# A change to a kernel

A Trainium2 kernel in raw Bass. Each change is traced through the code before it is run; then its result is given, and at the end why.

## The inputs

From the reference program:

~~~python
kernel_name = 'mk_cond_seq_d1_seqx_r4_90f3f4'
~~~

The reference program's inputs, by name, type and shape:

~~~text
x: float32 [8, 256, 256]
cond_1024: float32 [8, 256]
mask_BxS_bf1: bool [8, 256]
L0_cond_wq: float32 [256, 256]
L0_cond_bq: float32 [256]
L0_cond_wk: float32 [256, 256]
L0_cond_bk: float32 [256]
L0_cond_wv: float32 [256, 256]
L0_cond_bv: float32 [256]
L0_cond_wo: float32 [256, 256]
L0_cond_bo: float32 [256]
L0_cond_ln1_g: float32 [256]
L0_cond_ln1_b: float32 [256]
L0_cond_ada1_w: float32 [256, 512]
L0_cond_ada1_b: float32 [512]
L0_cond_ln2_g: float32 [256]
L0_cond_ln2_b: float32 [256]
L0_cond_ada2_w: float32 [256, 512]
L0_cond_ada2_b: float32 [512]
L0_cond_ff_w1: float32 [256, 1024]
L0_cond_ff_b1: float32 [1024]
L0_cond_ff_w2: float32 [1024, 256]
L0_cond_ff_b2: float32 [256]
~~~

## The kernel

This version passes the check below. Parts that the changes do not touch are left out, as marked.

~~~python
from contextlib import ExitStack
import concourse.bass as bass
from concourse import mybir
ALU = mybir.AluOpType
ACT = mybir.ActivationFunctionType
F32 = mybir.dt.float32
F32R = mybir.dt.float32r
U8 = mybir.dt.uint8
AX_X = mybir.AxisListType.X
P = 128
B, S, H, NH = 8, 256, 256, 16
HD = H // NH
ROT = HD // 2
FF = 4 * H
CC = H // P
TT = S // P
FC = FF // P
EPS = 1e-5
SCALE = float(HD) ** -0.5
MASKED = 1e30
G4 = 4
CHUNKS = 2 * NH // 2
SLOTS = 2 * NH // G4
HALF = NH // 2
ROW_MASK = 3 * HD
ROWS_A = ROW_MASK + 1
ROW_MAX = ROWS_A
ROWS_B = ROW_MAX + 2
W_QK, W_V = 0, CC * 2 * H
W_O = W_V + CC * H
W_1 = W_O + CC * H
W_2 = W_1 + CC * FF
W_ALL = W_2 + FC * H
W_CHUNK = 1024
VECS = {}
# ... lines 36 to 40 left out
N_VEC = _at
PARTS = ((0, 0), (1, 0), (0, 1))
def block_kernel(nc, x_d, condT_d, mask_row_d, mask_col_d, weights_d, ada_d, vecs_d, rope_d,
                 bo_d, bff2_d, ident_d, out_d):
    ctx = ExitStack()
    with ctx:
        def sb(name, shape, dt=F32):
            return ctx.enter_context(nc.sbuf_tensor(name, shape, dt))
        def ps(name, shape):
            return ctx.enter_context(nc.psum_tensor(name, shape, F32))
        def sem(name):
            return ctx.enter_context(nc.semaphore(name))
        x_sb = sb("x_sb", [P, B * TT, H])
# ... lines 54 to 56 left out
        rope = sb("rope", [P, 2, S])
        ident = sb("ident", [P, P])
        bo_bc = sb("bo_bc", [P, H])
        bff2_bc = sb("bff2_bc", [P, H])
# ... lines 61 to 74 left out
        qk32 = sb("qk32", [P, 4, S])
        h32 = qk32[:, 0:CC, :]
        rcos = sb("rcos", [P, 4, S])
        rsin = sb("rsin", [P, 4, S])
        parts = sb("parts", [P, 2, 2, 2, S], F32R)
# ... lines 80 to 91 left out
        aT32 = sb("aT32", [P, CC, S])
        a_s = sb("a_s", [P, 2, CC, S], F32R)
# ... lines 94 to 98 left out
        scratch = nc.dram_tensor("scratch", [2, 2, 2, 2, P, S], F32, kind="Internal").ap()
        mask_dram = nc.dram_tensor("mask_dram", [B, S], F32, kind="Internal").ap()
        BT = 4
        NBLK = B * TT // BT
        TB = BT * P
        h2s = qs[:, :, :, :].rearrange("p a h s -> p (a h s)").rearrange(
            "p (t l c n) -> p t l c n", t=NBLK, l=2, c=CC)
        mlp_room = ks[:, :, :, :].rearrange("p a h s -> p (a h s)")
        AHEAD = 4
        gs = mlp_room[:, 0:AHEAD * 2 * TB].rearrange("p (f l n) -> p f l n", f=AHEAD, l=2)
        h2_32 = rcos[:, :, :].rearrange("p a s -> p (a s)").rearrange("p (c n) -> p c n", c=CC)
# ... lines 110 to 113 left out
        xn2 = v_all[:, 0:BT // TT, :, :].rearrange("p a t c -> p (a t) c")
        ps_y = ps_m2[:, :, :].rearrange("p a (i c) -> p (a i) c", i=2)
        cond_in, x_in, small_in, ada_in = sem("cond_in"), sem("x_in"), sem("small_in"), sem("ada_in")
# ... lines 117 to 120 left out
            sem("mask_ready"), sem("mask_out"), sem("mod_ready"), sem("mod_added"), sem("aff_half"), sem("aff_ready"))
        norm_step, xn_ready, xn_turned, h_copied, h_hi, h_lo = (
            sem("norm_step"), sem("xn_ready"), sem("xn_turned"), sem("h_copied"), sem("h_hi"), sem("h_lo"))
        bo_added = sem("bo_added")
        qk_ready, qk_copied, v_ready, v_copied, v_ones_ready = (
            sem("qk_ready"), sem("qk_copied"), sem("v_ready"), sem("v_copied"), sem("v_ones_ready"))
        cos_done, sin_done, even_rotated, odd_rotated, qk_hi, qk_lo, qk_lo_odd = (
            sem("cos_done"), sem("sin_done"), sem("even_rotated"), sem("odd_rotated"), sem("qk_hi"), sem("qk_lo"),
            sem("qk_lo_odd"))
        scratch_written = sem("scratch_written")
        stack_in = [sem("stack_in0"), sem("stack_in1")]
        maxrow_in = [sem("maxrow_in0"), sem("maxrow_in1")]
        max_scores, max_taken, max_hi, max_lo, max_turned, max_copied = (
            sem("max_scores"), sem("max_taken"), sem("max_hi"), sem("max_lo"), sem("max_turned"), sem("max_copied"))
        scores_ready, exp_done, pv_done, o_copied, o_turned = (
            sem("scores_ready"), sem("exp_done"), sem("pv_done"), sem("o_copied"), sem("o_turned"))
        den_done, o_normed, on_turned, a_copied, a_hi, a_lo, attn_ready, attn_added = (
            sem("den_done"), sem("o_normed"), sem("on_turned"), sem("a_copied"), sem("a_hi"), sem("a_lo"),
            sem("attn_ready"), sem("attn_added"))
        var_ready, rstd_ready, n2_step, xn2_ready, xn2_turned, h2_copied, h2_hi, h2_lo, bff2_added = (
            sem("var_ready"), sem("rstd_ready"), sem("n2_step"), sem("xn2_ready"), sem("xn2_turned"), sem("h2_copied"), sem("h2_hi"), sem("h2_lo"),
            sem("bff2_added"))
        f_ready, g_done, g_hi, g_lo, ff2_done, y_ready, y_added, out_written = (
            sem("f_ready"), sem("g_done"), sem("g_hi"), sem("g_lo"), sem("ff2_done"), sem("y_ready"), sem("y_added"),
            [sem("out_written0"), sem("out_written1")])
        def wait(eng, s, value):
            if not isinstance(value, int) or value > 0:
                eng.wait_ge(s, value)
        def lead(eng, *counts):
            for count in counts:
                if not isinstance(count, int):
                    eng.compute_val(count)
            eng.wait_ge(stacks_set, 1)
        def has(seq):
            return not isinstance(seq, int) or 0 <= seq < B
        def at(j, *which):
            return isinstance(j, int) and j in which
        def steps(eng, step):
            for j in range(-3, 1):
                step(j, j % 2)
            with eng.Fori(0, (B - 4) // 2) as i:
                step(2 * i + 1, 1)
                step(2 * i + 2, 0)
            for j in range(B - 3, B + 1):
                step(j, j % 2)
        def vec(name, k=0):
            col = VECS[name][0] + k
            return vecs[:, col:col + 1]
        EARLY = 100
        MISC = [
# ... lines 171 to 181 left out
        BANK = {name: n % 2 for n, (_, name, *_) in enumerate(MISC)}
        def wait_bank(pe, j, index):
            n, jj = index - 2, j
            for _ in range(2 * len(MISC)):
                if n < 0:
                    n, jj = n + len(MISC), jj - 1
                _, _, off, s, per, which = MISC[n]
                if has(jj + off):
                    pe.wait_ge(s, (jj + off) * per + which)
                    return
                n -= 2
            pe.wait_ge(mod_added, 2)
        block = ctx.enter_context(nc.Block())
        @block.sync
        def _(sp):
# ... lines 197 to 209 left out
            def load_stack(par, mask, half):
                heads = slice(half * HALF, (half + 1) * HALF)
                for t, k, rows in ((qs, 0, ((0, 0, 2), (2, 0, 1))), (ks, 1, ((0, 0, 1), (1, 0, 2)))):
                    src = scratch[par, k].rearrange("l e (i h) s -> (l e i) h s", h=NH)
                    for to, frm, n in rows:
                        sp.dma_start(t[to * HD:(to + n) * HD, par, heads, :].bitcast(F32),
                                     src[frm * HD:(frm + n) * HD, heads, :]).then_inc(stack_in[half], 16)
                sp.dma_start(ks[ROW_MASK:ROW_MASK + 1, par, heads, :].bitcast(F32),
                             mask.unsqueeze(1).to_broadcast([1, HALF, S])).then_inc(stack_in[half], 16)
            def load_max(par, turned, half):
                lead(sp, turned)
                sp.wait_ge(max_copied, turned)
                for l in range(2):
                    sp.dma_start(qs[ROW_MAX + l:ROW_MAX + l + 1, par, half * HALF:(half + 1) * HALF, :]
                                 .bitcast(F32),
                                 mT[l * HALF:(l + 1) * HALF, half, :].bitcast(F32)
                                 ).then_inc(maxrow_in[half], 16)
            def step(j, par):
                if has(j):
                    load_max(par, 2 * j + 2, 1)
                if has(j + 1):
                    if has(j - 1):
                        lead(sp, CHUNKS * j)
                        sp.wait_ge(scores_ready, CHUNKS * j)
                    else:
                        sp.wait_ge(stacks_set, 1)
                        sp.wait_ge(mask_out, 16)
                        sp.wait_ge(scratch_written, 16 * (j + 2))
                    load_stack(1 - par, mask_dram[bass.ds(j + 1, 1), :], 1)
                if has(j + 2):
                    lead(sp, j + 3)
                    sp.wait_ge(qk_lo_odd, j + 3)
                    sp.wait_ge(qk_lo, j + 3)
                    sp.wait_ge(qk_hi, j + 3)
                    if has(j):
                        lead(sp, 80 * (j + 1))
                        sp.wait_ge(stack_in[0], 80 * (j + 1))
                        sp.wait_ge(stack_in[1], 80 * (j + 1))
                    sp.dma_start(scratch[par].rearrange("k l e p s -> p (k l e) s"),
                                 parts[:, :, :, :, :].rearrange("p k l e s -> p (k l e) s").bitcast(F32)
                                 ).then_inc(scratch_written, 16)
                    lead(sp, 16 * (j + 3))
                    sp.wait_ge(scratch_written, 16 * (j + 3))
                    if has(j):
                        lead(sp, CHUNKS * j + CHUNKS // 2)
                        sp.wait_ge(scores_ready, CHUNKS * j + CHUNKS // 2)
                    else:
                        sp.wait_ge(stacks_set, 1)
                        sp.wait_ge(mask_out, 16)
                    load_stack(par, mask_dram[bass.ds(j + 2, 1), :], 0)
                if has(j + 1):
                    load_max(1 - par, 2 * j + 3, 0)
# ... lines 262 to 265 left out
                    sp.dma_start(out_d[2 * t + b].rearrange("(t p) c -> p t c", p=P),
                                 y_sb[:, b * TT:(b + 1) * TT, :]).then_inc(out_written[b], 16)
            for b in range(2):
                sp.wait_ge(out_written[b], 16 * NBLK)
        @block.gpsimd
        def _(pool):
            pool.memset(qs[0:64, :, :, :].bitcast(F32), 1.0)
            pool.memset(ks[0:64, :, :, :].bitcast(F32), -1.0).then_inc(stacks_set, 1)
            pool.memset(v_ones[:], 0.0).then_inc(v_ones_set, 1)
            pool.memset(minus_half[:], -0.5).then_inc(half_set, 1)
            def split_weights(n):
                cols = slice(n * W_CHUNK, (n + 1) * W_CHUNK)
                pool.wait_ge(w_in, 16 * (n - 1))
                pool.tensor_copy(wts[:, 0, cols], stage[:]).then_inc(w_hi, 1)
                pool.wait_ge(w_hi, n - 1)
                pool.tensor_tensor(wts[:, 1, cols], stage[:], wts[:, 0, cols].bitcast(F32),
                                   ALU.subtract).then_inc(w_split, 1)
            def inverse_deviation(n, count):
                pool.wait_ge(var_ready, count)
                pool.tensor_tensor(rstd[:, 0:n], var_eps[:, 0:n], minus_half[:, 0:n],
                                   ALU.pow).then_inc(rstd_ready, 1)
            def step(j, par):
                if has(j + 3):
                    if at(j, -3):
                        pool.wait_ge(half_set, 1)
                    else:
                        pool.wait_ge(xn_ready, j + 3)
                    inverse_deviation(TT, j + 4)
                if has(j + 2):
                    pool.wait_ge(qk_hi, j + 3)
                    pool.tensor_tensor(parts[:, :, 1, 1, :], rcos[:, 2:4, :],
                                       parts[:, :, 0, 1, :].bitcast(F32), ALU.subtract).then_inc(qk_lo_odd, 1)
                if has(j + 3):
                    pool.wait_ge(xn_ready, j + 4)
                    if at(j, -3):
                        pool.wait_ge(small_in, 16 * 7)
                    rows = x_sb[:, bass.ds((j + 3) * TT, TT), :]
                    pool.tensor_tensor(rows, rows, bo_bc[:].unsqueeze(1).to_broadcast([P, TT, H]),
                                       ALU.add).then_inc(bo_added, 1)
                if at(j, -3, -2, -1, 0):
                    split_weights(2 + j + 3)
                if has(j + 3):
                    pool.wait_ge(qk_copied, 2 * (j + 4))
                    wait(pool, even_rotated, j + 3)
                    pool.tensor_tensor(rsin[:], qk32[:],
                                       rope[:, 1:2, :].to_broadcast([P, 4, S]),
                                       ALU.mult).then_inc(sin_done, 1)
                    pool.wait_ge(sin_done, j + 4)
                    pool.wait_ge(cos_done, j + 4)
                    pool.tensor_tensor(rcos[:, 2:4, :], rcos[:, 2:4, :], rsin[:, 0:2, :],
                                       ALU.add).then_inc(odd_rotated, 1)
                if has(j + 1):
                    if at(j, -1):
                        pool.wait_ge(v_ones_set, 1)
                    pool.wait_ge(mask_ready, 2)
                    pool.wait_ge(v_copied, j + 2)
                    wait(pool, pv_done, SLOTS * j)
                    seq = v_all[:, bass.ds((j + 1) % 4, 1), :, :].rearrange("p a t c -> p (a t) c")
                    pool.tensor_copy(v_ones[:, 1 - par, :, :, 0:HD],
                                     seq.rearrange("p t (h d) -> p t h d", d=HD))
                    m = mask_col[:, bass.ds((j + 1) * TT, TT)]
                    pool.tensor_copy(v_ones[:, 1 - par, :, :, HD:HD + 1],
                                     m.unsqueeze(2).unsqueeze(3).to_broadcast([P, TT, NH, 1])
                                     ).then_inc(v_ones_ready, 1)
            steps(pool, step)
            for t in range(NBLK):
                wait(pool, xn2_ready, t)
                inverse_deviation(BT, B + t + 1)
                pool.wait_ge(xn2_ready, t + 1)
                rows = x_sb[:, t * BT:(t + 1) * BT, :]
                pool.tensor_tensor(rows, rows, bff2_bc[:].unsqueeze(1).to_broadcast([P, BT, H]),
                                   ALU.add).then_inc(bff2_added, 1)
                pool.wait_ge(h2_copied, t + 1)
                pool.wait_ge(scores_ready, CHUNKS * (B if t >= NBLK // 2 else B - 1))
                pool.tensor_copy(h2s[:, t, 0, :, :], h2_32).then_inc(h2_hi, 1)
                pool.wait_ge(h2_hi, t + 1)
                pool.tensor_tensor(h2s[:, t, 1, :, :], h2_32, h2s[:, t, 0, :, :].bitcast(F32),
                                   ALU.subtract).then_inc(h2_lo, 1)
        @block.scalar
        def _(act):
            act.dma_start(x_sb[:, 0:TT, :], x_d[0].rearrange("(t p) c -> p t c", p=P)).then_inc(x_in, 16)
            act.dma_start(stage[:], weights_d[:, 0:W_CHUNK]).then_inc(w_first_in, 16)
            act.dma_start(qk32[:, :, :].rearrange("p a s -> p (a s)"),
                          weights_d[:, W_CHUNK:2 * W_CHUNK]).then_inc(w_first_in, 16)
            def copy_max(seq, half):
                act.wait_ge(max_turned, 2 * seq + half + 1)
                wait(act, maxrow_in[half], 32 * seq)
                act.activation(mT[:, half, :], ps_m2[0:2 * HALF, BANK[f"max{half}"], 0:S], ACT.Copy).then_inc(max_copied, 1)
            def load_weights(n):
                if n == 2:
                    act.wait_ge(w_first, 2)
                else:
                    act.wait_ge(w_split, n - 2)
                act.dma_start(stage[:], weights_d[:, n * W_CHUNK:(n + 1) * W_CHUNK]).then_inc(w_in, 16)
            def copy_out(seq, g):
                act.wait_ge(pv_done, SLOTS * seq + 2 * g + 2)
                wait(act, o_turned, 2 * seq + g // 2)
                act.activation(oT[:, g, :], ps_o[:, 0:S], ACT.Copy).then_inc(o_copied, 1)
            def step(j, par):
                if at(j, -3, -2, -1, 0):
                    load_weights(2 + j + 3)
                for s in range(SLOTS):
# ... lines 368 to 414 left out
                    if s in (4, 5) and has(j + 3):
# ... lines 416 to 419 left out
                        for k in range(2):
                            op = act.activation(qk32[:, 2 * e + k, :], ps_m2[:, BANK[("qk_even", "qk_odd")[e]], k * S:(k + 1) * S],
                                                ACT.Identity, bias=vec("bqk", 2 * e + k))
                        op.then_inc(qk_copied, 1)
                    if s == 7 and has(j + 3):
                        act.wait_ge(v_ready, j + 4)
                        wait(act, v_ones_ready, j)
                        if at(j, -3):
                            act.wait_ge(mask_ready, 2)
# ... lines 429 to 434 left out
                    if s == 5 and at(j, B - 1):
                        copy_norm2(0)
            def copy_norm2(t):
                act.wait_ge(xn2_turned, t + 1)
                if t == 0:
                    act.wait_ge(qk_lo, B)
                    act.wait_ge(qk_lo_odd, B)
                else:
                    act.wait_ge(h2_lo, t)
                for c in range(CC):
                    for b in range(2):
                        op = act.activation(h2_32[:, c, b * S:(b + 1) * S],
                                            ps_t[:, c, b * S:(b + 1) * S], ACT.Identity,
                                            scale=aff[:, 1, 0, c, bass.ds(2 * t + b, 1)],
                                            bias=aff[:, 1, 1, c, bass.ds(2 * t + b, 1)])
                op.then_inc(h2_copied, 1)
            def gelu(n):
                f = n % FC
                act.wait_ge(f_ready, n + 1)
                wait(act, g_lo, n - 1)
                act.activation(g32[:, n % 2, :], ps_f[:, n % 3, :], ACT.Gelu,
                               bias=vec("ff_b1", f)).then_inc(g_done, 1)
                wait(act, ff2_done, n - AHEAD + 1)
                act.activation(gs[:, n % AHEAD, 0, :], ps_f[:, n % 3, :], ACT.Gelu,
                               bias=vec("ff_b1", f)).then_inc(g_hi, 1)
            steps(act, step)
            for n in range(NBLK * FC):
                gelu(n)
                if n % FC == 4 and n // FC + 1 < NBLK:
                    copy_norm2(n // FC + 1)
        @block.vector
        def _(dve):
            dve.sem_inc(a_lo, 1)
            dve.wait_ge(small_in, 16 * 7)
            dve.tensor_copy(mask_col[:], mask_u8[:]).then_inc(mask_ready, 1)
            dve.tensor_scalar(mask_row[:], mrow_u8[:], -1.0, MASKED, ALU.add, ALU.mult).then_inc(mask_ready, 1)
            dve.wait_ge(w_first_in, 32)
            first = (stage[:], qk32[:, :, :].rearrange("p a s -> p (a s)"))
            for n in range(2):
                dve.tensor_copy(wts[:, 0, n * W_CHUNK:(n + 1) * W_CHUNK], first[n]).then_inc(w_first_hi, 1)
            for n in range(2):
                cols = slice(n * W_CHUNK, (n + 1) * W_CHUNK)
                dve.wait_ge(w_first_hi, n + 1)
                dve.tensor_tensor(wts[:, 1, cols], first[n], wts[:, 0, cols].bitcast(F32),
                                  ALU.subtract).then_inc(w_first, 1)
            for n in range(2):
                dve.wait_ge(mod_ready, 1)
# ... lines 482 to 496 left out
            def norm_stats(seq_tile, n, step_sem, count, rstd_before):
                for t in range(n):
                    op = dve.bn_stats(stats[:, t, :], x_sb[:, bass.ds(seq_tile + t, 1), :].rearrange(
                        "p a c -> p (a c)"))
                op.then_inc(step_sem, 1)
                lead(dve)
                dve.wait_ge(step_sem, count + 1)
                for t in range(n):
                    op = dve.bn_aggr(mv[:, t, :], stats[:, t, :])
                op.then_inc(step_sem, 1)
                dve.wait_ge(step_sem, count + 2)
                wait(dve, rstd_ready, rstd_before)
                dve.tensor_scalar(var_eps[:, 0:n], mv[:, 0:n, 1:2].rearrange("p n a -> p (n a)"),
                                  EPS, None, ALU.add).then_inc(var_ready, 1)
            def norm_rows(rows, seq_tile, n, rstd_count, ready):
                dve.wait_ge(rstd_ready, rstd_count)
                for t in range(n):
                    op = dve.tensor_scalar(rows[:, t, :], x_sb[:, bass.ds(seq_tile + t, 1), :].rearrange(
                        "p a c -> p (a c)"), mv[:, t, 0:1], rstd[:, t:t + 1], ALU.subtract, ALU.mult)
                op.then_inc(ready, 1)
            def split_max(seq, half):
                dve.wait_ge(max_taken, NH * seq + HALF * (half + 1))
                wait(dve, max_turned, 2 * (seq - 1) + half + 1)
                dve.tensor_copy(mparts[:, half, :, 0, :].bitcast(F32R), m32[:, half, :, :]).then_inc(max_hi, 1)
                dve.wait_ge(max_hi, 2 * seq + half + 1)
                dve.tensor_tensor(mparts[:, half, :, 1, :], m32[:, half, :, :], mparts[:, half, :, 0, :],
                                  ALU.subtract).then_inc(max_lo, 1)
            def normalise(seq, pair):
                bank = ps_m2[:, BANK[f"o{pair}"], :]
                dve.wait_ge(o_turned, 2 * seq + pair + 2)
                dve.reciprocal(rden[:], bank.rearrange("p (n d) -> p n d", d=2 * HD)[:, :, HD:HD + 1]
                               .rearrange("p n a -> p (n a)")).then_inc(den_done, 1)
                dve.wait_ge(den_done, 2 * seq + pair + 1)
                wait(dve, on_turned, seq + 1)
                num = bank.rearrange("p (g t j d) -> p g t j d", g=2, t=TT, j=G4)
                den = rden[:].rearrange("p (g t j) -> p g t j", g=2, t=TT)
                for t in range(TT):
                    op = dve.tensor_tensor(
                        o_n[:, t, pair * P:(pair + 1) * P].rearrange("p (g j d) -> p g j d", g=2, j=G4),
                        num[:, :, t, :, 0:HD],
                        den[:, :, t, :].unsqueeze(3).to_broadcast([P, 2, G4, HD]), ALU.mult)
                op.then_inc(o_normed, 1)
            def step(j, par):
                if has(j + 3):
                    if isinstance(j, int) and j + 3 < 1:
                        dve.wait_ge(x_in, 16 * B)
                    norm_stats((j + 3) * TT, TT, norm_step, 2 * (j + 3), j + 3)
                for s in range(SLOTS):
                    if has(j + 1):
                        for h in (2 * s, 2 * s + 1):
                            dve.wait_ge(max_scores, NH * (j + 1) + h + 1)
                            if h % HALF == 0:
                                wait(dve, max_lo, 2 * j + h // HALF + 1)
                            dve.tensor_reduce(
                                m32[:, h // HALF, :, h % HALF:h % HALF + 1].rearrange("p t a -> p (t a)"),
                                ps_max[:, h % 2, :].rearrange("p (t n) -> p t n", t=TT),
                                AX_X, ALU.max).then_inc(max_taken, 1)
                    if s == 0 and has(j + 3):
                        wait(dve, xn_turned, j + 3)
                        norm_rows(xn, (j + 3) * TT, TT, j + 4, xn_ready)
                    if s == 1 and at(j, B - 1):
                        norm_stats(0, BT, n2_step, 0, B)
                    if s == 2 and at(j, B - 1):
                        dve.wait_ge(v_ones_ready, B)
                        norm_rows(xn2, 0, BT, B + 1, xn2_ready)
                    if s == 1 and has(j - 1):
                        normalise(j - 1, 1)
                    if s == 0 and has(j + 2):
                        dve.wait_ge(sin_done, j + 3)
                        dve.wait_ge(cos_done, j + 3)
                        dve.tensor_tensor(rcos[:, 0:2, :], rcos[:, 0:2, :], rsin[:, 2:4, :],
                                          ALU.subtract).then_inc(even_rotated, 1)
                    if s == 1 and has(j + 2):
                        dve.wait_ge(qk_hi, j + 3)
                        dve.wait_ge(even_rotated, j + 3)
                        dve.tensor_tensor(parts[:, :, 1, 0, :], rcos[:, 0:2, :],
                                          parts[:, :, 0, 0, :].bitcast(F32), ALU.subtract).then_inc(qk_lo, 1)
                    if s == 3 and has(j + 3):
                        dve.wait_ge(h_hi, j + 4)
                        dve.tensor_tensor(hs[:, 1, :, :], h32, hs[:, 0, :, :].bitcast(F32),
                                          ALU.subtract).then_inc(h_lo, 1)
                    if s == 4 and has(j - 1):
                        dve.wait_ge(a_hi, j)
                        dve.tensor_tensor(a_s[:, 1, :, :], aT32[:], a_s[:, 0, :, :].bitcast(F32),
                                          ALU.subtract).then_inc(a_lo, 1)
                    if s == 3 and has(j + 1):
                        split_max(j + 1, 0)
                    if s == 6 and has(j - 1):
                        dve.wait_ge(attn_ready, j + 1)
                        dve.wait_ge(bo_added, j)
                        rows = x_sb[:, bass.ds((j - 1) * TT, TT), :]
                        dve.tensor_tensor(rows, ps_m2[:, BANK["proj_o"], :].rearrange("p (t c) -> p t c", t=TT), rows,
                                          ALU.add).then_inc(attn_added, 1)
                    if s == 5 and has(j):
                        normalise(j, 0)
                    if s == 6 and has(j + 3):
                        dve.wait_ge(qk_copied, 2 * (j + 4))
                        wait(dve, qk_lo, j + 3)
                        wait(dve, qk_lo_odd, j + 3)
                        dve.tensor_tensor(rcos[:], qk32[:], rope[:, 0:1, :].to_broadcast([P, 4, S]),
                                          ALU.mult).then_inc(cos_done, 1)
                    if s == 7 and has(j + 1):
                        split_max(j + 1, 1)
            steps(dve, step)
            def add_residual(t):
                for b in range(2):
                    if b == 0:
                        dve.wait_ge(y_ready, t + 1)
                    else:
                        dve.wait_ge(ff2_done, (t + 1) * FC)
                    dve.wait_ge(bff2_added, t + 1)
                    wait(dve, out_written[b], 16 * t)
                    dve.tensor_tensor(y_sb[:, b * TT:(b + 1) * TT, :], ps_y[:, b * TT:(b + 1) * TT, :],
                                      x_sb[:, t * BT + b * TT:t * BT + (b + 1) * TT, :],
                                      ALU.add).then_inc(y_added, 1)
            for n in range(NBLK * FC):
                t, f = n // FC, n % FC
                dve.wait_ge(g_done, n + 1)
                dve.wait_ge(g_hi, n + 1)
                dve.tensor_tensor(gs[:, n % AHEAD, 1, :], g32[:, n % 2, :],
                                  gs[:, n % AHEAD, 0, :].bitcast(F32), ALU.subtract).then_inc(g_lo, 1)
                if f == 3 and t > 0:
                    add_residual(t - 1)
                if t + 1 < NBLK:
                    if f == 0:
                        if t == 0:
                            dve.wait_ge(attn_added, 4)
                        norm_stats((t + 1) * BT, BT, n2_step, 2 * (t + 1), B + t + 1)
                    if f == 1:
                        dve.wait_ge(xn2_turned, t + 1)
                        norm_rows(xn2, (t + 1) * BT, BT, B + t + 2, xn2_ready)
            add_residual(NBLK - 1)
        @block.tensor
        def _(pe):
            for free in (o_turned, on_turned, attn_ready):
                pe.sem_inc(free, 1)
            pe.wait_ge(cond_in, 16)
# ... lines 634 to 644 left out
            def w(l, col, n):
                return wts[:, l, col:col + n]
            def score_max(seq, par, h):
                if h % HALF == 0:
                    pe.wait_ge(stack_in[h // HALF], 80 * (seq + 1))
                wait(pe, max_taken, NH * seq + h - 1)
                for t in range(TT):
                    op = pe.matmul(ps_max[:, h % 2, t * S:(t + 1) * S],
                                   qs[0:ROWS_A, par, h, t * P:(t + 1) * P], ks[0:ROWS_A, par, h, :],
                                   start=True, stop=True)
                op.then_inc(max_scores, 1)
            def score_exp(seq, par, s):
                g, kt = s // 2, s % 2
                if s % (SLOTS // 2) == 0:
                    pe.wait_ge(maxrow_in[s // (SLOTS // 2)], 32 * (seq + 1))
                for c in (2 * s, 2 * s + 1):
                    wait(pe, exp_done, CHUNKS * seq + (c - 2 if c >= 3 else {0: 0, 1: -2, 2: -1}[c]))
                    for i in range(2):
                        h = g * G4 + 2 * (c % 2) + i
                        op = pe.matmul(ps_sc[:, c % 3, i, :], ks[0:ROWS_B, par, h, kt * P:(kt + 1) * P],
                                       qs[0:ROWS_B, par, h, :], start=True, stop=True)
                    op.then_inc(scores_ready, 1)
            def times_v(seq, par, s):
                g, kt = s // 2, s % 2
                if s == 0:
                    pe.wait_ge(v_ones_ready, seq + 1)
                pe.wait_ge(exp_done, CHUNKS * seq + 2 * s + 2)
                if kt == 0:
                    wait(pe, o_copied, NH // G4 * seq + g)
                for i in range(G4):
                    op = pe.matmul(ps_o[i * 32:(i + 1) * 32, 0:S], v_ones[:, par, kt, g * G4 + i, :],
                                   pT[:, s % 2, i, :], start=(kt == 0), stop=(kt == TT - 1))
                op.then_inc(pv_done, 1)
            def turn_max(seq, half):
                pe.wait_ge(max_lo, 2 * seq + half + 1)
                for t in range(TT):
                    op = pe.transpose(ps_m2[0:2 * HALF, BANK[f"max{half}"], t * P:(t + 1) * P],
                                      mparts[:, half, t, :, :].rearrange("p l h -> p (l h)"), ident[:])
                op.then_inc(max_turned, 1)
            def turn_out(seq, pair):
                pe.wait_ge(o_copied, NH // G4 * seq + 2 * pair + 2)
                for g in range(2):
                    for t in range(TT):
                        col = (g * TT + t) * P
                        op = pe.transpose(ps_m2[:, BANK[f"o{pair}"], col:col + P], oT[:, 2 * pair + g, t * P:(t + 1) * P], ident[:])
                op.then_inc(o_turned, 1)
            def turn_rows(src, name, done):
                for c in range(CC):
                    for t in range(TT):
                        op = pe.transpose(ps_m2[:, BANK[name], c * S + t * P:c * S + (t + 1) * P],
                                          src[:, t, c * P:(c + 1) * P], ident[:])
                op.then_inc(done, 1)
            def rows_times(acts, col, name, done):
                for t in range(TT):
                    for n, (lw, la) in enumerate(PARTS):
                        for c in range(CC):
                            op = pe.matmul(ps_m2[:, BANK[name], t * H:(t + 1) * H], acts[:, la, c, t * P:(t + 1) * P],
                                           w(lw, col + c * H, H), start=(n == 0 and c == 0),
                                           stop=(n == 2 and c == CC - 1))
                op.then_inc(done, 1)
# ... lines 705 to 737 left out
            def step(j, par):
                def turns(place):
                    for index, (where, name, off, _, _, _) in enumerate(MISC):
                        if where == place and has(j + off):
                            wait_bank(pe, j, index)
                            misc(j, name)
                for s in range(SLOTS):
                    if has(j):
                        score_exp(j, par, s)
                    turns(EARLY + s)
                    if s == 4 and at(j, B - 1):
                        turn_norm2(0)
                    if at(j, B) and s in (1, 2, 4, 5):
                        ff1({1: 0, 2: 1, 4: 2, 5: 3}[s])
                    if has(j + 1):
                        score_max(j + 1, 1 - par, 2 * s)
                        score_max(j + 1, 1 - par, 2 * s + 1)
                    if s == 0 and has(j - 1):
                        times_v(j - 1, 1 - par, SLOTS - 1)
                    if s > 0 and has(j):
                        times_v(j, par, s - 1)
                    turns(s)
            def turn_norm2(t):
                pe.wait_ge(xn2_ready, t + 1)
                if t == 0:
                    pe.wait_ge(max_taken, NH * B)
                else:
                    pe.wait_ge(h2_copied, t)
                for c in range(CC):
                    for i in range(BT):
                        op = pe.transpose(ps_t[:, c, i * P:(i + 1) * P], xn2[:, i, c * P:(c + 1) * P], ident[:])
                op.then_inc(xn2_turned, 1)
            def ff1(n):
                t, f = n // FC, n % FC
                if f == 0:
                    pe.wait_ge(h2_lo, t + 1)
                if n == 0:
                    pe.wait_ge(w_split, 4)
                if n < 3:
                    pe.wait_ge(exp_done, CHUNKS * B)
                else:
                    pe.wait_ge(g_hi, n - 2)
                for k, (lw, la) in enumerate(PARTS):
                    for c in range(CC):
                        op = pe.matmul(ps_f[:, n % 3, :], w(lw, W_1 + c * FF + f * P, P), h2s[:, t, la, c, :],
                                       start=(k == 0 and c == 0), stop=(k == 2 and c == CC - 1))
                op.then_inc(f_ready, 1)
            def ff2(n):
                t, f = n // FC, n % FC
                pe.wait_ge(g_lo, n + 1)
                for i in range(BT):
                    if f == 0 and i % 2 == 0:
                        if t == 0:
                            pe.wait_ge(attn_added, B)
                        else:
                            pe.wait_ge(y_added, 2 * (t - 1) + i // 2 + 1)
                    for k, (lw, la) in enumerate(PARTS):
                        op = pe.matmul(ps_y[:, i, :], gs[:, n % AHEAD, la, i * P:(i + 1) * P],
                                       w(lw, W_2 + f * H, H), start=(f == 0 and k == 0 and i % 2 == 0),
                                       stop=(f == FC - 1 and k == 2), skip_group_check=True)
                    if f == FC - 1 and i == 1:
                        op.then_inc(y_ready, 1)
                op.then_inc(ff2_done, 1)
            steps(pe, step)
            for n in range(NBLK * FC):
                ff2(n)
                if n + AHEAD < NBLK * FC:
                    ff1(n + AHEAD)
                if n % FC == 2 and n // FC + 1 < NBLK:
                    turn_norm2(n // FC + 1)
def _chunks(a):
    c = a.shape[0] // P
    return a.reshape(c, P, -1).transpose(1, 0, 2).reshape(P, -1)
def kernel(**inputs):
    import numpy as np
    import concourse.bacc as bacc
    from concourse.bass_utils import run_bass_kernel_spmd
    a = {k.removeprefix("L0_cond_"): np.asarray(v) for k, v in inputs.items()}
    def rotary_columns(w, odd):
        return w.reshape(w.shape[0], NH, ROT, 2)[:, :, :, odd].transpose(0, 2, 1).reshape(w.shape[0], P)
# ... lines 818 to 824 left out
    rope = np.stack([np.cos(ang), np.sin(ang)]).transpose(2, 0, 1).astype(np.float32)
# ... lines 826 to 840 left out
    args = [nc.dram_tensor(k, v.shape, mybir.dt.from_np(v.dtype), kind="ExternalInput").ap()
            for k, v in arrays.items()]
    out = nc.dram_tensor("out_dram", (B, S, H), F32, kind="ExternalOutput").ap()
# ... lines 844 to 847 left out
~~~

## The check

Each version is built for the chip and then run in the instruction-level simulator with its race detector on. The run must end, and the outputs must be finite and agree with the reference within bounds. A version can fail by a data race, a semaphore race, a deadlock, NaN or inf, wrong values, a read of memory that it has not written, or a refusal by the build. The simulator fills memory that was never written with NaN and refuses most reads of bytes that still belong to an earlier tile.

## Change 1, to the kernel above

~~~diff
--- before.py
+++ after.py
@@ -124,9 +124,8 @@
         bo_added = sem("bo_added")
         qk_ready, qk_copied, v_ready, v_copied, v_ones_ready = (
             sem("qk_ready"), sem("qk_copied"), sem("v_ready"), sem("v_copied"), sem("v_ones_ready"))
-        cos_done, sin_done, even_rotated, odd_rotated, qk_hi, qk_lo, qk_lo_odd = (
-            sem("cos_done"), sem("sin_done"), sem("even_rotated"), sem("odd_rotated"), sem("qk_hi"), sem("qk_lo"),
-            sem("qk_lo_odd"))
+        cos_done, sin_done, even_rotated, odd_rotated, qk_hi, qk_lo = (
+            sem("cos_done"), sem("sin_done"), sem("even_rotated"), sem("odd_rotated"), sem("qk_hi"), sem("qk_lo"))
         scratch_written = sem("scratch_written")
         stack_in = [sem("stack_in0"), sem("stack_in1")]
         maxrow_in = [sem("maxrow_in0"), sem("maxrow_in1")]
@@ -238,7 +237,6 @@
                     load_stack(1 - par, mask_dram[bass.ds(j + 1, 1), :], 1)
                 if has(j + 2):
                     lead(sp, j + 3)
-                    sp.wait_ge(qk_lo_odd, j + 3)
                     sp.wait_ge(qk_lo, j + 3)
                     sp.wait_ge(qk_hi, j + 3)
                     if has(j):
@@ -269,6 +267,7 @@
                 sp.wait_ge(out_written[b], 16 * NBLK)
         @block.gpsimd
         def _(pool):
+            pool.sem_inc(a_lo, 1)
             pool.memset(qs[0:64, :, :, :].bitcast(F32), 1.0)
             pool.memset(ks[0:64, :, :, :].bitcast(F32), -1.0).then_inc(stacks_set, 1)
             pool.memset(v_ones[:], 0.0).then_inc(v_ones_set, 1)
@@ -293,8 +292,11 @@
                     inverse_deviation(TT, j + 4)
                 if has(j + 2):
                     pool.wait_ge(qk_hi, j + 3)
-                    pool.tensor_tensor(parts[:, :, 1, 1, :], rcos[:, 2:4, :],
-                                       parts[:, :, 0, 1, :].bitcast(F32), ALU.subtract).then_inc(qk_lo_odd, 1)
+                    wait(pool, scratch_written, 16 * (j + 2))
+                    pool.tensor_tensor(parts[:, :, 1, :, :].rearrange("p k e s -> p e k s"),
+                                       rcos[:, :, :].rearrange("p (e k) s -> p e k s", e=2),
+                                       parts[:, :, 0, :, :].bitcast(F32).rearrange("p k e s -> p e k s"),
+                                       ALU.subtract).then_inc(qk_lo, 1)
                 if has(j + 3):
                     pool.wait_ge(xn_ready, j + 4)
                     if at(j, -3):
@@ -304,16 +306,6 @@
                                        ALU.add).then_inc(bo_added, 1)
                 if at(j, -3, -2, -1, 0):
                     split_weights(2 + j + 3)
-                if has(j + 3):
-                    pool.wait_ge(qk_copied, 2 * (j + 4))
-                    wait(pool, even_rotated, j + 3)
-                    pool.tensor_tensor(rsin[:], qk32[:],
-                                       rope[:, 1:2, :].to_broadcast([P, 4, S]),
-                                       ALU.mult).then_inc(sin_done, 1)
-                    pool.wait_ge(sin_done, j + 4)
-                    pool.wait_ge(cos_done, j + 4)
-                    pool.tensor_tensor(rcos[:, 2:4, :], rcos[:, 2:4, :], rsin[:, 0:2, :],
-                                       ALU.add).then_inc(odd_rotated, 1)
                 if has(j + 1):
                     if at(j, -1):
                         pool.wait_ge(v_ones_set, 1)
@@ -327,6 +319,21 @@
                     pool.tensor_copy(v_ones[:, 1 - par, :, :, HD:HD + 1],
                                      m.unsqueeze(2).unsqueeze(3).to_broadcast([P, TT, NH, 1])
                                      ).then_inc(v_ones_ready, 1)
+                if has(j - 1):
+                    pool.wait_ge(a_hi, j)
+                    pool.tensor_tensor(a_s[:, 1, :, :], aT32[:], a_s[:, 0, :, :].bitcast(F32),
+                                       ALU.subtract).then_inc(a_lo, 1)
+                if has(j + 3):
+                    pool.wait_ge(qk_copied, 2 * (j + 4))
+                    pool.tensor_tensor(rsin[:], qk32[:],
+                                       rope[:, 1:2, :].to_broadcast([P, 4, S]),
+                                       ALU.mult).then_inc(sin_done, 1)
+                    pool.wait_ge(sin_done, j + 4)
+                    pool.wait_ge(cos_done, j + 4)
+                    pool.tensor_tensor(rcos[:, 2:4, :], rcos[:, 2:4, :], rsin[:, 0:2, :],
+                                       ALU.add).then_inc(odd_rotated, 1)
+                    pool.tensor_tensor(rcos[:, 0:2, :], rcos[:, 0:2, :], rsin[:, 2:4, :],
+                                       ALU.subtract).then_inc(even_rotated, 1)
             steps(pool, step)
             for t in range(NBLK):
                 wait(pool, xn2_ready, t)
@@ -438,7 +445,6 @@
                 act.wait_ge(xn2_turned, t + 1)
                 if t == 0:
                     act.wait_ge(qk_lo, B)
-                    act.wait_ge(qk_lo_odd, B)
                 else:
                     act.wait_ge(h2_lo, t)
                 for c in range(CC):
@@ -460,11 +466,10 @@
             steps(act, step)
             for n in range(NBLK * FC):
                 gelu(n)
-                if n % FC == 4 and n // FC + 1 < NBLK:
+                if n % FC == 2 and n // FC + 1 < NBLK:
                     copy_norm2(n // FC + 1)
         @block.vector
         def _(dve):
-            dve.sem_inc(a_lo, 1)
             dve.wait_ge(small_in, 16 * 7)
             dve.tensor_copy(mask_col[:], mask_u8[:]).then_inc(mask_ready, 1)
             dve.tensor_scalar(mask_row[:], mrow_u8[:], -1.0, MASKED, ALU.add, ALU.mult).then_inc(mask_ready, 1)
@@ -537,10 +542,6 @@
                         den[:, :, t, :].unsqueeze(3).to_broadcast([P, 2, G4, HD]), ALU.mult)
                 op.then_inc(o_normed, 1)
             def step(j, par):
-                if has(j + 3):
-                    if isinstance(j, int) and j + 3 < 1:
-                        dve.wait_ge(x_in, 16 * B)
-                    norm_stats((j + 3) * TT, TT, norm_step, 2 * (j + 3), j + 3)
                 for s in range(SLOTS):
                     if has(j + 1):
                         for h in (2 * s, 2 * s + 1):
@@ -552,33 +553,28 @@
                                 ps_max[:, h % 2, :].rearrange("p (t n) -> p t n", t=TT),
                                 AX_X, ALU.max).then_inc(max_taken, 1)
                     if s == 0 and has(j + 3):
+                        if at(j, -3):
+                            dve.wait_ge(x_in, 16 * B)
+                        norm_stats((j + 3) * TT, TT, norm_step, 2 * (j + 3), j + 3)
+                    if s == 1 and has(j + 3):
                         wait(dve, xn_turned, j + 3)
                         norm_rows(xn, (j + 3) * TT, TT, j + 4, xn_ready)
+                    if s == 1 and has(j - 1):
+                        normalise(j - 1, 1)
+                    if s == 0 and at(j, B):
+                        norm_stats(BT, BT, n2_step, 2, B + 1)
+                    if s == 2 and at(j, B):
+                        dve.wait_ge(xn2_turned, 1)
+                        norm_rows(xn2, BT, BT, B + 2, xn2_ready)
                     if s == 1 and at(j, B - 1):
                         norm_stats(0, BT, n2_step, 0, B)
                     if s == 2 and at(j, B - 1):
                         dve.wait_ge(v_ones_ready, B)
                         norm_rows(xn2, 0, BT, B + 1, xn2_ready)
-                    if s == 1 and has(j - 1):
-                        normalise(j - 1, 1)
-                    if s == 0 and has(j + 2):
-                        dve.wait_ge(sin_done, j + 3)
-                        dve.wait_ge(cos_done, j + 3)
-                        dve.tensor_tensor(rcos[:, 0:2, :], rcos[:, 0:2, :], rsin[:, 2:4, :],
-                                          ALU.subtract).then_inc(even_rotated, 1)
-                    if s == 1 and has(j + 2):
-                        dve.wait_ge(qk_hi, j + 3)
-                        dve.wait_ge(even_rotated, j + 3)
-                        dve.tensor_tensor(parts[:, :, 1, 0, :], rcos[:, 0:2, :],
-                                          parts[:, :, 0, 0, :].bitcast(F32), ALU.subtract).then_inc(qk_lo, 1)
                     if s == 3 and has(j + 3):
                         dve.wait_ge(h_hi, j + 4)
                         dve.tensor_tensor(hs[:, 1, :, :], h32, hs[:, 0, :, :].bitcast(F32),
                                           ALU.subtract).then_inc(h_lo, 1)
-                    if s == 4 and has(j - 1):
-                        dve.wait_ge(a_hi, j)
-                        dve.tensor_tensor(a_s[:, 1, :, :], aT32[:], a_s[:, 0, :, :].bitcast(F32),
-                                          ALU.subtract).then_inc(a_lo, 1)
                     if s == 3 and has(j + 1):
                         split_max(j + 1, 0)
                     if s == 6 and has(j - 1):
@@ -592,7 +588,6 @@
                     if s == 6 and has(j + 3):
                         dve.wait_ge(qk_copied, 2 * (j + 4))
                         wait(dve, qk_lo, j + 3)
-                        wait(dve, qk_lo_odd, j + 3)
                         dve.tensor_tensor(rcos[:], qk32[:], rope[:, 0:1, :].to_broadcast([P, 4, S]),
                                           ALU.mult).then_inc(cos_done, 1)
                     if s == 7 and has(j + 1):
@@ -617,14 +612,13 @@
                                   gs[:, n % AHEAD, 0, :].bitcast(F32), ALU.subtract).then_inc(g_lo, 1)
                 if f == 3 and t > 0:
                     add_residual(t - 1)
-                if t + 1 < NBLK:
-                    if f == 0:
-                        if t == 0:
-                            dve.wait_ge(attn_added, 4)
-                        norm_stats((t + 1) * BT, BT, n2_step, 2 * (t + 1), B + t + 1)
-                    if f == 1:
-                        dve.wait_ge(xn2_turned, t + 1)
-                        norm_rows(xn2, (t + 1) * BT, BT, B + t + 2, xn2_ready)
+                k = (n + 9) // FC
+                if 2 <= k < NBLK and n == 8 * k - 9:
+                    dve.wait_ge(attn_added, (k + 1) * BT // TT)
+                    norm_stats(k * BT, BT, n2_step, 2 * k, B + k)
+                if 2 <= k < NBLK and n == 8 * k - 8:
+                    dve.wait_ge(xn2_turned, k)
+                    norm_rows(xn2, k * BT, BT, B + k + 1, xn2_ready)
             add_residual(NBLK - 1)
         @block.tensor
         def _(pe):
@@ -749,6 +743,8 @@
                         turn_norm2(0)
                     if at(j, B) and s in (1, 2, 4, 5):
                         ff1({1: 0, 2: 1, 4: 2, 5: 3}[s])
+                    if at(j, B) and s == 6:
+                        turn_norm2(1)
                     if has(j + 1):
                         score_max(j + 1, 1 - par, 2 * s)
                         score_max(j + 1, 1 - par, 2 * s + 1)
@@ -803,8 +799,8 @@
                 ff2(n)
                 if n + AHEAD < NBLK * FC:
                     ff1(n + AHEAD)
-                if n % FC == 2 and n // FC + 1 < NBLK:
-                    turn_norm2(n // FC + 1)
+                if n % FC == 6 and n // FC + 2 < NBLK:
+                    turn_norm2(n // FC + 2)
 def _chunks(a):
     c = a.shape[0] // P
     return a.reshape(c, P, -1).transpose(1, 0, 2).reshape(P, -1)
~~~

### Trace

1. The diff, hunk by hunk.
   - Semaphore list: `qk_lo_odd` goes.
   - sync: its wait goes; `qk_lo` and `qk_hi` remain.
   - gpsimd top: `pool.sem_inc(a_lo, 1)` arrives.
   - gpsimd low part: one subtract over all of `parts[:, :, 1]` and `rcos`, incrementing `qk_lo`, with a new `scratch_written` wait.
   - gpsimd rotation (`rsin`, `rcos`): moves to the end of the step and gains `even_rotated`. Its wait on `even_rotated` goes.
   - gpsimd: the `a_s[:, 1]` subtract arrives under `has(j - 1)`, with `pool.wait_ge(a_hi, j)`.
   - scalar: the `qk_lo_odd` wait goes; `copy_norm2` moves from `n % FC == 4` to 2.
   - vector: `norm_stats` moves into s == 0 and `norm_rows` to s == 1. The rotation, `qk_lo` and `a_lo` work goes. The second MLP norm moves to j == B; later ones move to n = 8k-9 and 8k-8.
   - tensor: `turn_norm2(1)` at j == B, s == 6; later ones at `n % FC == 6` for block `n // FC + 2`.

2. Removed name. `qk_lo_odd` was waited on in sync, in `copy_norm2` and before the `cos_done` product. All three waits leave with the declaration, and the `qk_lo` waits beside them now cover both halves, so no name dangles.

3. The joined subtract. The out view `p e k s` of `parts[:, :, 1]` has shape [P, 2, 2, S]. `rcos` viewed as `p (e k) s -> p e k s` gives index 2e + k, matching the old pairing of `rcos[:, 2:4]` with e = 1. All operands are SBUF, so the GpSimd bar on PSUM is not touched. The overwrite of `parts` against the scratch DMA is guarded by `wait(pool, scratch_written, 16 * (j + 2))`. At j = -2 the value is 0; at j = 2 it is 64, four finished writes, with the fifth not started because sync waits for `qk_lo` 5. This closes.

4. Does the rotation read unfinished data? Both in-place ops follow waits on `sin_done` j+4 and `cos_done` j+4. One writes `rcos[:, 2:4]` from `rsin[:, 0:2]`, the other `rcos[:, 0:2]` from `rsin[:, 2:4]`; these are disjoint. The next `rsin` write, at j+1, follows `pool.wait_ge(qk_hi, j + 4)` in the same step. The act lines that make `qk_hi` are left out, but its values need the rotated rows. The next `rcos` write on vector waits for `qk_lo` j+3, which now follows reads of the whole buffer. The Trainium skill's GPSIMD engine page warns that cores are not mutually ordered between Pool instructions; here each core reads its own partitions only, and the page says only of a read of partitions that a different core wrote that it should rest on a semaphore. The printed waits supply a semaphore for the products.

5. `norm_rows` at s == 1. In step j vector needs `max_scores` through NH*(j+1)+4 before it increments `xn_ready` to j+4. PE issues those scores at its s = 1. Whether PE turns `xn` before that depends on the left-out MISC list, so this place stays undecided.

6. The a-path in a middle step, j = 3. Pool waits for `a_hi` 3 (seq 2). Vector runs `normalise(2, 1)` at s == 1 of step 3, and act then makes `a_hi`. Pool increments `a_lo`, PE projects, and vector waits for `attn_ready` 4 at s == 6. Pool afterwards waits for `qk_copied` 14 and `cos_done` 7, the latter also at vector's s == 6 but after `attn_added`. Pool's `a_lo` stands before its wait for `cos_done`, so no cycle appears in the middle.

7. The a-path in the last steps, B = 8. `steps` runs j = 5, 6, 7, 8 as Python ints. At j = 8, `has(j - 1)` is has(7), true, so pool executes `pool.wait_ge(a_hi, 8)` inside `steps(pool, step)`. Before the change pool had nothing to do at j = 8. What does pool owe after that point? The loop after `steps` starts with `inverse_deviation(BT, B + t + 1)`, whose `rstd_ready` increment is the ninth.

8. The count of `rstd_ready`. Inside the steps `inverse_deviation(TT, j + 4)` runs under `has(j + 3)`, j = -3 through 4, eight increments. The ninth exists only after the loop, hence after pool's j = 8 step and its `a_hi` 8 wait.

9. Who needs the ninth, and when? Vector at j = B-1 = 7: at s == 1, `norm_stats(0, BT, n2_step, 0, B)` waits for `rstd_ready` 8 and increments `var_ready` to 9. At s == 2, `norm_rows(xn2, 0, BT, B + 1, xn2_ready)` begins with `dve.wait_ge(rstd_ready, 9)`. Vector stops there until pool leaves its loop.

10. Can `a_hi` reach 8 while vector stands at j = 7, s == 2? `a_hi` 8 is the value for seq 7: the old vector code waited for `a_hi` j in step j and then split seq j-1. Seq 7's `aT32` comes from turning `o_n`, which `normalise(7, 0)` writes at step 7 s == 5 and `normalise(7, 1)` at step 8 s == 1. Both lie after the stuck wait in vector's program, and the Trainium skill's TensorE page calls the VectorE queue strict FIFO. The act lines that increment `a_hi` are left out. An increment for seq 7 before its `o_n` exists would copy wrong data, and the earlier kernel's use of count j after `normalise(j - 1, 1)` shows one increment per sequence.

11. The cycle is therefore: vector at j = 7, s == 2 waits for `rstd_ready` 9; pool at j = 8 waits for `a_hi` 8; `a_hi` 8 waits through `on_turned` and `o_normed` for vector's later instructions. In the old code vector itself made `a_lo`, and pool passed j = 8 with no wait, so the ninth `rstd_ready` came in time.

12. Remaining places. Had vector gone on, the new `norm_stats(BT, BT, n2_step, 2, B + 1)` continues the counts 3 and 4, and `norm_rows` at j = 8 wants `rstd_ready` 10 after `xn2_turned` 1. For k = 2 the waits fall at n = 7 and n = 8, with `n2_step` base 4 and `attn_added` 6; for k = 3 at n = 15 and 16, with 8. PE's `turn_norm2(1)` waits for `xn2_ready` 2 and `h2_copied` 1; at n = 6 and n = 14 it turns blocks 2 and 3. The counts agree.

13. Weighing. Step 5 is only possible, resting on unseen placement. Steps 7 to 11 hold on every schedule, because each wait stands, in fixed program order, ahead of an increment that its own supplier needs first. No wrong access in the printed lines comes before it. The forecast is that the run stops in the last steps with vector, pool and act waiting on one another.

Verdict before the run: it deadlocks (chance of passing: 4 in 100).

### Result

The version deadlocked.

~~~text
DeadlockException: Deadlock detected!
simulate(): machine quiescent with 13 timeline(s) still parked — deadlock:
  Core 0: DVE waits for PL, PL waits for ACT, ACT waits for PE, PE waits for DVE.
  The program has branches, so an instruction said to be still to come may never run.
  Core 0: DVE is stuck at I-2204 (TensorScalarPtr, kernel.py:519): rstd_ready (Sem162) is 8 and must be >= 9. PL I-553 (TensorTensor, kernel.py:284) would add 1, but comes 1 instruction after I-551, where PL is stuck; 3 more instructions would add to it.
  Core 0: PL is stuck at I-551 (TensorTensor, kernel.py:324): a_hi (Sem157) is 7 and must be >= 8. ACT I-1383 (Activation, kernel.py:404) would add 1, but comes 24 instructions after I-1348, where ACT is stuck.
~~~

## Trying a fix

Steps 7 to 11 found it: DVE at kernel.py:519 has `rstd_ready` 8, needs 9; PL, at I-551 with `a_hi` 7 of 8, stands one instruction before that supplier. Block 0's Pool work, up to `h2_lo` 1 for `ff1(0)`, must precede the last `a_s` split.

~~~diff
--- before.py
+++ after.py
@@ -320,5 +320,5 @@
                                      m.unsqueeze(2).unsqueeze(3).to_broadcast([P, TT, NH, 1])
                                      ).then_inc(v_ones_ready, 1)
-                if has(j - 1):
+                if has(j - 1) and not at(j, B):
                     pool.wait_ge(a_hi, j)
                     pool.tensor_tensor(a_s[:, 1, :, :], aT32[:], a_s[:, 0, :, :].bitcast(F32),
@@ -349,4 +349,8 @@
                 pool.tensor_tensor(h2s[:, t, 1, :, :], h2_32, h2s[:, t, 0, :, :].bitcast(F32),
                                    ALU.subtract).then_inc(h2_lo, 1)
+                if t == 0:
+                    pool.wait_ge(a_hi, B)
+                    pool.tensor_tensor(a_s[:, 1, :, :], aT32[:], a_s[:, 0, :, :].bitcast(F32),
+                                       ALU.subtract).then_inc(a_lo, 1)
         @block.scalar
         def _(act):
~~~

Pool now gives `rstd_ready` 9 and `h2_lo` 1 before it waits for `a_hi` 8. Vector reaches `normalise(7, 1)` at j = 8, s == 1, before it needs `rstd_ready` 10, and `a_lo` still gets one increment per sequence. The risk is the tail, never reached so far: the moved MLP norms, and the left-out place of the last attention turn. The printed counts there agree, so a pass is likelier than not. Chance of passing: 82 in 100.

The patched version passed the check.

The run confirms that the new order lets the steps and the tail finish; it was not run on a chip. The patch cures the fault. `rstd_ready` 9 had to precede the `a_hi` 8 wait. The try's "must precede" for `h2_lo` rests on the left-out place of the attention turn, and no run tested it alone. Given up: the last `a_s` split waits behind block 0's split. Block 1's `inverse_deviation` stays behind `a_hi` 8, as change 1 had it. Block 0's work might instead stand in Pool's step j = 7; whether it is free of a cycle there rests on the left-out places of the attention turns.

## Why change 1 failed

Program order on each queue decides the case: a wait must not stand ahead of an increment that the wait's own supplier needs first. The order comes from the Pool step under `has(j - 1)`, which runs before the loop after `steps(pool, step)`. Before the change vector made `a_lo`, so Pool went straight to that loop.

A chip would hang too (not run): the semaphore waits are the kernel's own, and the Trainium skill's debugging page names an unsatisfiable set of waits as a cause.

The trace in hindsight. The forecast was right, and steps 7 to 11 decided it. Step 13 names only vector, Pool and ACT; in the message PE also stands in the cycle, between ACT and vector, as the `on_turned` link of step 11 implies.

Step 7's "Before the change pool had nothing to do at j = 8" holds: every old Pool block needs `has(j + 1)` or more, except `split_weights`, which stops at j = 0. In step 4 the `qk_lo` j+3 is the count in the writing step's own j; counted from the step that rotates, as that step counts `qk_hi`, it is j+4.

Steps 4, 5 and 10 rested partly on left-out lines (`qk_hi`, MISC order, `a_hi`). The message bears out step 10's link, since it has ACT's next `a_hi` increment still behind ACT's own wait. Step 5's doubt and the tail counts of step 12 are answered by the patched version, which ran to the end with those lines unchanged.

To carry over. When work with a wait moves to another engine's queue, check the last loop steps: list what that queue still owes after the new wait, and whether the wait's supplier needs any of it first.
